# A change to a kernel

A Trainium2 kernel in Tile for eight cores. Each change is traced through the code before it is run; then its result is given, and at the end why.

## The inputs

From the reference program:

~~~python
kernel_name = 'mk_decoder_preln_d1_seqx_r4_526f86'
~~~

The reference program's inputs, by name, type and shape, before any split over the cores:

~~~text
x: bfloat16 [4, 512, 512]
ctx_2048: bfloat16 [4, 512, 512]
L0_attn_Wq: bfloat16 [512, 512]
L0_attn_Wk: bfloat16 [128, 512]
L0_attn_Wv: bfloat16 [128, 512]
L0_attn_Wo: bfloat16 [512, 512]
L0_ffn_w_gate: bfloat16 [2048, 512]
L0_ffn_w_up: bfloat16 [2048, 512]
L0_ffn_w_down: bfloat16 [512, 2048]
~~~

## The kernel

This version passes the check below.

~~~python
import numpy as np
from concourse import bass, mybir
from concourse.masks import make_identity
BF = mybir.dt.bfloat16
F32 = mybir.dt.float32
I8 = mybir.dt.int8
ACT = mybir.ActivationFunctionType
ALU = mybir.AluOpType
AX = mybir.AxisListType
MANUAL = {mybir.EngineType.PE}
GROUPS = [list(range(8))]
NEG = -1e30
MAGIC = 12582912.0
EPS = 1e-5
def input_shard_spec():
    c8 = ("core_a", "core_b", "hbm")
    return {
        "x": (("core_a", "core_b"), None, None),
        "ctx_2048": (("core_a", "core_b"), None, None),
        "L0_ffn_w_gate": (c8, None),
        "L0_ffn_w_up": (c8, None),
        "L0_ffn_w_down": (None, c8),
    }
def kernel(tc, ins, outs):
    nc = tc.nc
    out = outs[0]
    V, S, G, T_ = nc.vector, nc.scalar, nc.gpsimd, nc.tensor
    from contextlib import ExitStack
    with ExitStack() as es:
        cp = es.enter_context(tc.sbuf_pool(name="const", bufs=1))
        wk = es.enter_context(tc.sbuf_pool(name="work", bufs=2))
        w1 = es.enter_context(tc.sbuf_pool(name="work1", bufs=1))
        pp = es.enter_context(tc.sbuf_pool(name="probs", bufs=4))
        ps_x = es.enter_context(tc.psum_pool(name="ps_x", bufs=2))
        ps_s = es.enter_context(tc.psum_pool(name="ps_s", bufs=2))
        ps_o = es.enter_context(tc.psum_pool(name="ps_o", bufs=1))
        ps_m = es.enter_context(tc.psum_pool(name="ps_m", bufs=1))
        xn = cp.tile([128, 4, 512], BF, name="xn")
        for t in range(4):
            (nc.sync if t % 2 == 0 else nc.scalar).dma_start(
                out=xn[:, t], in_=ins["x"][0, t * 128:(t + 1) * 128, :])
        wnat = {}
        for n, q in (("L0_attn_Wq", nc.sync), ("L0_attn_Wk", nc.scalar), ("L0_attn_Wv", nc.scalar)):
            o = ins[n].shape[0]
            wnat[n] = cp.tile([128, o // 128, 512], BF, name=n)
            q.dma_start(out=wnat[n][:], in_=ins[n][:, :].rearrange("(t p) i -> p t i", p=128))
        fw = cp.tile([128, 3, 1024], BF, name="fw")
        nc.scalar.dma_start(out=fw[:, 0].rearrange("p (t i) -> p t i", t=2),
                            in_=ins["L0_ffn_w_gate"][:, :].rearrange("(t p) i -> p t i", p=128))
        nc.sync.dma_start(out=fw[:, 1].rearrange("p (t i) -> p t i", t=2),
                          in_=ins["L0_ffn_w_up"][:, :].rearrange("(t p) i -> p t i", p=128))
        nc.scalar.dma_start(out=fw[:, 2].rearrange("p (t i) -> p t i", t=4),
                            in_=ins["L0_ffn_w_down"][:, :].rearrange("(t p) i -> p t i", p=128))
        wo = cp.tile([128, 4, 512], BF, name="wo")
        nc.sync.dma_start(out=wo[:], in_=ins["L0_attn_Wo"][:, :].rearrange("(t p) i -> p t i", p=128))
        pid = nc.partition_id()
        par = pid % 2
        xo = cp.tile([128, 2, 512], BF, name="xo")
        co = cp.tile([128, 2, 512], BF, name="co")
        for dst, src in ((xo, ins["x"]), (co, ins["ctx_2048"])):
            v = src[0, :, :].rearrange("(t s w p) f -> s w p t f", t=2, s=2, w=2)
            for s in range(2):
                nc.sync.dma_start(out=dst[64 * s:64 * s + 64, :, :], in_=v[s, bass.ds(par, 1)])
        ident = cp.tile([128, 128], BF, name="ident")
        make_identity(nc, ident[:])
        nhalf = cp.tile([128, 4], F32, name="nhalf")
        G.memset(nhalf[:], -0.5)
        wqT = cp.tile([128, 4, 4, 8, 32], BF, name="wqT")
        V.memset(wqT[:].rearrange("p k j g d -> p (k j g d)").bitcast(F32), 0.0)
        wkT = cp.tile([128, 4, 8, 32], BF, name="wkT")
        V.memset(wkT[:].rearrange("p k g d -> p (k g d)").bitcast(F32), 0.0)
        ones = cp.tile([128, 128], F32, name="ones")
        V.memset(ones[:], 1.0)
        ones_b = cp.tile([128, 128], BF, name="ones_b")
        V.memset(ones_b[:], 1.0)
        d32 = cp.tile([128, 32], BF, name="d32")
        G.tensor_tensor(d32[:], ident[:, 0:32], ident[:, 32:64], ALU.add)
        G.tensor_tensor(d32[:], d32[:], ident[:, 64:96], ALU.add)
        G.tensor_tensor(d32[:], d32[:], ident[:, 96:128], ALU.add)
        big = cp.tile([128, 2, 192], BF, name="big")
        G.memset(big[:].rearrange("p a b -> p (a b)").bitcast(F32), 0.0)
        for i in range(4):
            v = big[32 * i:32 * i + 32]
            G.affine_select(out=v, in_=v, compare_op=ALU.is_ge, fill=NEG, base=64,
                            pattern=[[32, 2], [-1, 192]], channel_multiplier=1)
        def layernorm_stats(src, n, tag):
            st = wk.tile([128, n, 6], F32, name="st" + tag)
            mv = wk.tile([128, n, 2], F32, name="mv" + tag)
            rs = wk.tile([128, n], F32, name="rs" + tag)
            for t in range(n):
                V.bn_stats(st[:, t], src(t))
                V.bn_aggr(mv[:, t], st[:, t])
            G.tensor_scalar(rs[:], mv[:, :, 1], EPS, None, ALU.add)
            G.tensor_tensor(rs[:], rs[:], nhalf[:, 0:n], ALU.pow)
            return mv, rs
        xl = cp.tile([128, 4, 512], BF, name="xl")
        xlT = cp.tile([128, 4, 512], BF, name="xlT")
        bq = cp.tile([128, 192], BF, name="bq")
        mq = cp.tile([128, 512], BF, name="mq")
        e16 = cp.tile([1, 4, 32], BF, name="e16")
        onerow = cp.tile([1, 512], BF, name="onerow")
        mv, rs = layernorm_stats(lambda t: xn[:, t], 4, "a")
        sel = cp.tile([128, 2, 4, 64], BF, name="sel")
        G.memset(sel[:].rearrange("p a b c -> p (a b c)").bitcast(F32), 0.0)
        for rb in range(2):
            G.tensor_copy(sel[:, rb, :, 32 * rb:32 * rb + 32], d32[:].unsqueeze(1).to_broadcast([128, 4, 32]))
        mk = cp.tile([128, 2, 128], BF, name="mk")
        G.tensor_copy(mk[:], big[:, :, bass.ds(64 - par * 64, 128)])
        G.memset(e16[:], 0.0)
        G.memset(e16[:, :, 16:17], 1.0)
        G.memset(onerow[:], 1.0)
        mxh = [cp.tile([128, 2, 2, 2, 4, 32], BF, name="mxh%d" % T) for T in range(2)]
        for T in range(2):
            G.memset(mxh[T][:].rearrange("p a b c d e -> p (a b c d e)").bitcast(F32), 0.0)
        G.memset(bq[:].bitcast(F32), 0.0)
        for i in range(2):
            v = bq[64 * i:64 * i + 64]
            G.affine_select(out=v, in_=v, compare_op=ALU.is_ge, fill=NEG, base=64,
                            pattern=[[-1, 192]], channel_multiplier=1)
        G.memset(mq[:].bitcast(F32), 0.0)
        G.tensor_copy(mq[:, 384:512], bq[:, bass.ds(64 - par * 64, 128)])
        vp = cp.tile([128, 4, 8, 17], BF, name="vp")
        G.memset(vp[:, :, :, 16:17], 1.0)
        vT = cp.tile([128, 2, 4, 2, 65], BF, name="vT")
        G.memset(vT[:, :, :, :, 64:65], 1.0)
        for k in range(4):
            pt = ps_x.tile([128, 4, 128], BF, name="x")
            for ob in range(4):
                T_.transpose(pt[:, ob], wnat["L0_attn_Wq"][:, ob, k * 128:(k + 1) * 128], ident[:])
            S.copy(wqT[:, k, :, :, 0:16].rearrange("p j g d -> p g j d"),
                          pt[:].rearrange("p b (g j d) -> p (b g) j d", g=2, j=4))
        pt = ps_x.tile([128, 4, 128], BF, name="x")
        for k in range(4):
            T_.transpose(pt[:, k], wnat["L0_attn_Wk"][:, 0, k * 128:(k + 1) * 128], ident[:])
        S.copy(wkT[:, :, :, 0:16], pt[:].rearrange("p k (g d) -> p k g d", d=16))
        wvT = cp.tile([128, 4, 128], BF, name="wvT")
        pt = ps_x.tile([128, 4, 128], BF, name="x")
        for k in range(4):
            T_.transpose(pt[:, k], wnat["L0_attn_Wv"][:, 0, k * 128:(k + 1) * 128], ident[:])
        S.copy(wvT[:], pt[:])
        for t in range(4):
            V.tensor_scalar(xl[:, t], xn[:, t], mv[:, t, 0:1], rs[:, t:t + 1], ALU.subtract, ALU.mult)
            pt = ps_s.tile([128, 4, 128], BF, name="s")
            for k in range(4):
                T_.transpose(pt[:, k], xl[:, t, k * 128:(k + 1) * 128], ident[:])
            V.tensor_copy(xlT[:, :, t * 128:(t + 1) * 128], pt[:])
        qT = [cp.tile([128, 4, 4, 64], BF, name="qT%d" % s) for s in range(2)]
        kT = [cp.tile([128, 512], BF, name="kT%d" % s) for s in range(2)]
        own = xlT[:].rearrange("p k (t w q) -> p k t w q", t=4, w=2)
        def qk(s):
            pm = ps_m.tile([128, 512], F32, name="mm")
            for k in range(4):
                T_.matmul(pm[:], wkT[:, k, 4 * s:4 * s + 4, :], xlT[:, k, :], start=(k == 0), stop=False)
            T_.matmul(pm[:], e16[:].rearrange("p c d -> p (c d)"), onerow[:], start=False, stop=True)
            S.copy(kT[s][:], pm[:])
            yield
            pm = ps_s.tile([128, 4, 4, 64], F32, name="s")
            for jj in range(4):
                for k in range(4):
                    T_.matmul(pm[:, jj], wqT[:, k, jj, 4 * s:4 * s + 4, :], own[:, k, :, bass.ds(par, 1), :],
                              start=(k == 0), stop=(k == 3))
                if jj % 2:
                    (V.tensor_copy if jj == 1 else S.copy)(
                        qT[s][:, :, jj - 1:jj + 1, :].rearrange("p t j q -> p j t q"), pm[:, jj - 1:jj + 1])
                yield
        woT = cp.tile([128, 4, 512], BF, name="woT")
        def v_and_rest():
            pm = ps_m.tile([128, 4, 128], F32, name="mm")
            for t in range(4):
                for k in range(4):
                    T_.matmul(pm[:, t], xlT[:, k, t * 128:(t + 1) * 128], wvT[:, k], start=(k == 0), stop=(k == 3))
            S.copy(vp[:, :, :, 0:16], pm[:].rearrange("p t (g d) -> p t g d", d=16))
            yield
            for T in range(2):
                pt = ps_s.tile([128, 4, 128], BF, name="s")
                for nb in range(4):
                    T_.transpose(pt[:, nb], co[:, T, nb * 128:(nb + 1) * 128], ident[:])
                S.copy(vT[:, T, :, :, 0:64], pt[:].rearrange("p n (h c) -> p n h c", h=2))
                yield
            for k in range(4):
                pt = ps_s.tile([128, 4, 128], BF, name="s")
                for ob in range(4):
                    T_.transpose(pt[:, ob], wo[:, ob, k * 128:(k + 1) * 128], ident[:])
                S.copy(woT[:, k].rearrange("p (b o) -> p b o", b=4), pt[:])
                yield
        def max_pass(T, s, res):
            for t2 in range(2):
                t = 2 * T + t2
                W = (t + 1) * 128
                npk = 2 if t < 2 else 1
                for jp0 in range(0, 2, npk):
                    for c in range(4):
                        r = slice(32 * c, 32 * c + 32)
                        st = ps_x.tile([128, npk, W], F32, name="x")
                        for i in range(npk):
                            T_.matmul(st[:, i], qT[s][r, t, 2 * (jp0 + i):2 * (jp0 + i) + 2, :],
                                      kT[s][r, 0:W], start=True, stop=(T == 1))
                            for rb in range(2 if T == 0 else 0):
                                T_.matmul(st[:, i, W - 128:W], sel[r, rb, 0:2, :], mk[r, rb, :],
                                          start=False, stop=(rb == 1))
                        if T == 0:
                            V.tensor_reduce(mxh[T][:, s, t2, jp0:jp0 + npk, c, 16], st[:], axis=AX.X,
                                            op=ALU.max, negate=True)
                        else:
                            jk = wk.tile([128, 512], BF, name="jk")
                            V.tensor_tensor_reduce(jk[:, 0:W], st[:, 0], mq[:, 512 - W:512], -1.0, 3e38,
                                                   ALU.add, ALU.min, mxh[T][:, s, t2, jp0, c, 16:17])
                        yield
            q2 = wk.tile([128, 2, 4, 64], BF, name="q2_%d" % s)
            pt = ps_m.tile([128, 4, 128], BF, name="mm")
            for t2 in range(2):
                for jp in range(2):
                    T_.transpose(pt[:, t2 * 2 + jp], mxh[T][:, s, t2, jp].rearrange("p c d -> p (c d)"), ident[:])
            V.tensor_tensor(q2[:].rearrange("p t j q -> p (t j q)"), pt[:].rearrange("p a b -> p (a b)"),
                            qT[s][:, 2 * T:2 * T + 2].rearrange("p t j q -> p (t j q)"), ALU.add)
            res[s] = q2
            yield
        def exp_pass(T, s, res, on):
            q2 = res[s]
            ot = ps_o.tile([128, 4, 4, 17], F32, name="o")
            state = {"first": True}
            last = 2 * T + 1
            def pv(k, cs, pr):
                for i, c in enumerate(cs):
                    g = 4 * s + c
                    for j in range(4):
                        if k < last:
                            T_.matmul(ot[:, c, j, :], pr[:, i, j * 128:j * 128 + 128], vp[:, k, g, :],
                                      start=state["first"], stop=False, skip_group_check=True)
                        else:
                            T_.matmul(ot[64:128, c, j, :], pr[:, i, j * 64:j * 64 + 64], vp[:, k, g, :],
                                      start=False, stop=True, skip_group_check=True)
                        state["first"] = False
            pend = []
            for k in range(2 * T + 2):
                for c0 in range(0, 4, 2):
                    cs = (c0, c0 + 1)
                    rr = [slice(32 * c, 32 * c + 32) for c in cs]
                    ks = slice(k * 128, (k + 1) * 128)
                    st = ps_s.tile([128, 2, 512], F32, name="s")
                    pr = pp.tile([128, 2, 512], BF, name="p")
                    if k < last:
                        sv = st[:].rearrange("p i (j t q) -> p i j t q", j=4, t=2)
                        for i, r in enumerate(rr):
                            T_.matmul(sv[:, i], kT[s][r, ks], q2[r].rearrange("p t j q -> p j t q"),
                                      start=True, stop=(k < last - 1))
                        for rb in range(2 if k == last - 1 else 0):
                            for i, r in enumerate(rr):
                                T_.matmul(sv[:, i, :, 0, :], mk[r, rb, :], sel[r, rb], start=False, stop=(rb == 1))
                        S.activation(pr[:], st[:], ACT.Exp, scale=0.25)
                    else:
                        for i, r in enumerate(rr):
                            T_.matmul(st[:, i, 0:256], kT[s][r, ks], q2[r, 1], start=True, stop=False)
                        for rb in range(2):
                            for i, r in enumerate(rr):
                                T_.matmul(st[:, i, 0:256], mk[r, rb, :], sel[r, rb], start=False, stop=(rb == 1))
                        S.activation(pr[:, :, 0:256], st[:, :, 0:256], ACT.Exp, scale=0.25)
                    pend.append((k, cs, pr))
                    yield
                    if len(pend) > 2:
                        pv(*pend.pop(0))
                        yield
            while pend:
                pv(*pend.pop(0))
                yield
            ov = ot[:].rearrange("p c j d -> p (c j) d")
            rr = wk.tile([128, 16], F32, name="rr")
            V.reciprocal(rr[:], ov[:, :, 16])
            V.tensor_tensor(on[:, s * 256:(s + 1) * 256].rearrange("p (a d) -> p a d", d=16), ov[:, :, 0:16],
                            rr[:].unsqueeze(2).to_broadcast([128, 16, 16]), ALU.mult)
            yield
        x3 = cp.tile([128, 2, 512], F32, name="x3")
        def cross(T, on):
            pt = ps_m.tile([128, 4, 128], BF, name="mm")
            for k in range(4):
                T_.transpose(pt[:, k], on[:, k * 128:(k + 1) * 128], ident[:])
            oT = wk.tile([128, 4, 128], BF, name="oT")
            S.copy(oT[:], pt[:])
            yield
            pm = ps_m.tile([128, 512], F32, name="mm")
            for k in range(4):
                T_.matmul(pm[:], oT[:, k], woT[:, k], start=(k == 0), stop=(k == 3))
            x2 = wk.tile([128, 512], F32, name="x2")
            V.tensor_tensor(x2[:], pm[:], xo[:, T], ALU.add)
            mv, rs = layernorm_stats(lambda _: x2[:], 1, "b")
            qx = wk.tile([128, 512], BF, name="qx")
            V.tensor_scalar(qx[:], x2[:], mv[:, 0, 0:1], rs[:, 0:1], ALU.subtract, ALU.mult)
            yield
            yield
            yield
            rs2 = [slice(0, 64), slice(64, 128)]
            nm = wk.tile([128, 2, 4], F32, name="nm")
            dg = w1.tile([128, 2, 4, 128], BF, name="dg")
            for mb in range(4):
                sts = [ps_x.tile([128, 512], F32, name="x") for _ in range(2)]
                for hh in range(2):
                    T_.matmul(sts[hh][:], qx[rs2[hh], mb * 128:(mb + 1) * 128], co[rs2[hh], T, :], start=True, stop=True)
                for hh in range(2):
                    V.tensor_reduce(nm[:, hh, mb:mb + 1], sts[hh][:], axis=AX.X, op=ALU.max, negate=True)
                    V.tensor_scalar(dg[:, hh, mb], ident[:], nm[:, hh, mb:mb + 1], None, ALU.mult)
                yield
            prs = []
            for nb in range(4):
                st = ps_s.tile([128, 2, 512], F32, name="s")
                pr = pp.tile([128, 2, 512], BF, name="p")
                for hh in range(2):
                    T_.matmul(st[:, hh], co[rs2[hh], T, nb * 128:(nb + 1) * 128], qx[rs2[hh], :], start=True, stop=False)
                for hh in range(2):
                    T_.matmul(st[:, hh], ones_b[:], dg[:, hh], start=False, stop=True)
                S.activation(pr[:], st[:], ACT.Exp, scale=0.125)
                prs.append(pr)
                yield
            rn = wk.tile([128, 4, 2, 64], BF, name="rn")
            for hh in range(2):
                ot = ps_o.tile([128, 4, 65], F32, name="o")
                for mb in range(4):
                    for nb in range(4):
                        T_.matmul(ot[:, mb], prs[nb][:, hh, mb * 128:mb * 128 + 128], vT[:, T, nb, hh],
                                  start=(nb == 0), stop=(nb == 3))
                rx = wk.tile([128, 4], F32, name="rx")
                V.reciprocal(rx[:], ot[:, :, 64])
                V.tensor_tensor(rn[:, :, hh], ot[:, :, 0:64], rx[:].unsqueeze(2).to_broadcast([128, 4, 64]), ALU.mult)
                yield
            pt = ps_m.tile([128, 4, 128], BF, name="mm")
            for mb in range(4):
                T_.transpose(pt[:, mb], rn[:, mb].rearrange("p h c -> p (h c)"), ident[:])
            V.tensor_tensor(x3[:, T], x2[:], pt[:].rearrange("p a b -> p (a b)"), ALU.add)
            yield
        wq_all = cp.tile([128, 3, 8, 1024], BF, name="wq_all")
        wq_mine = cp.tile([128, 3, 1024], BF, name="wq_mine")
        fwT = cp.tile([128, 3, 1024], BF, name="fwT")
        asum = cp.tile([128, 4], F32, name="asum")
        G.memset(asum[:], 0.0)
        tot_all = cp.tile([128, 8, 4], F32, name="tot_all")
        wsc = cp.tile([128, 4], F32, name="wsc")
        thr = cp.tile([128, 2, 4], F32, name="thr")
        def w_sum():
            junk = w1.tile([128, 1024], BF, name="junk")
            for m in range(3):
                S.activation(junk[:], fw[:, m], ACT.Abs, accum_out=asum[:, m:m + 1])
            pm = ps_m.tile([128, 4], F32, name="mm")
            T_.matmul(pm[:], ones[:], asum[:], start=True, stop=True)
            tot = cp.tile([128, 4], F32, name="tot")
            V.tensor_copy(tot[:], pm[:])
            with tc.collective(replica_groups=GROUPS, shared_outs=[tot_all[:]], sems=1, stream="tot") as cc:
                (recv,) = cc.sems
                inc = cc.remote_dma_broadcast_einops(tot_all[:], tot[:], remote_sem=recv, repeat="R p f -> S p R f")
                cc.wait_inc(recv, inc, acquire=[tot_all[:]])
            yield
        def w_transpose():
            for m in range(3):
                if m < 2:
                    pt = ps_s.tile([128, 4, 2, 128], BF, name="s")
                    for k in range(4):
                        for ob in range(2):
                            T_.transpose(pt[:, k, ob], fw[:, m, ob * 512 + k * 128:ob * 512 + (k + 1) * 128], ident[:])
                else:
                    pt = ps_s.tile([128, 2, 4, 128], BF, name="s")
                    for ii in range(2):
                        for ob in range(4):
                            T_.transpose(pt[:, ii, ob], fw[:, m, ob * 256 + ii * 128:ob * 256 + (ii + 1) * 128], ident[:])
                S.copy(fwT[:, m], pt[:].rearrange("p a b c -> p (a b c)"))
                yield
        def w_ternary():
            V.tensor_reduce(wsc[:], tot_all[:].rearrange("p r f -> p f r"), axis=AX.X, op=ALU.add)
            V.tensor_scalar(wsc[:], wsc[:], 1.0 / 1048576.0, EPS, ALU.mult, ALU.add)
            V.tensor_scalar(thr[:, 0], wsc[:], 0.5, None, ALU.mult)
            V.tensor_scalar(thr[:, 1], wsc[:], -0.5, None, ALU.mult)
            for m in range(3):
                neg = w1.tile([128, 1024], BF, name="neg")
                V.tensor_scalar(neg[:], fwT[:, m], thr[:, 1, m:m + 1], None, ALU.is_lt)
                V.tensor_scalar(wq_mine[:, m], fwT[:, m], thr[:, 0, m:m + 1], None, ALU.is_gt)
                V.tensor_tensor(wq_mine[:, m], wq_mine[:, m], neg[:], ALU.subtract)
                with tc.collective(replica_groups=GROUPS, shared_outs=[wq_all[:, m]], sems=1, stream="w%d" % m) as cc:
                    (recv,) = cc.sems
                    inc = cc.remote_dma_broadcast_einops(wq_all[:, m], wq_mine[:, m], remote_sem=recv,
                                                         repeat="R p f -> S p R f")
                    cc.wait_inc(recv, inc, acquire=[wq_all[:, m]])
                yield
        def ffn(T):
            mv, rs = layernorm_stats(lambda _: x3[:, T], 1, "c")
            xl3 = w1.tile([128, 512], F32, name="xl3")
            V.tensor_scalar(xl3[:], x3[:, T], mv[:, 0, 0:1], rs[:, 0:1], ALU.subtract, ALU.mult)
            sc = wk.tile([128, 8], F32, name="sc")
            V.tensor_reduce(sc[:, 0:1], xl3[:], axis=AX.X, op=ALU.max, apply_absolute_value=True)
            V.tensor_scalar(sc[:, 1:2], sc[:, 0:1], 1.0 / 127.0, EPS, ALU.mult, ALU.add)
            V.reciprocal(sc[:, 2:3], sc[:, 1:2])
            xq8 = wk.tile([128, 512], I8, name="xq8")
            xq = wk.tile([128, 512], BF, name="xq")
            V.tensor_scalar(xq8[:], xl3[:], sc[:, 2:3], None, ALU.mult)
            V.tensor_copy(xq[:], xq8[:])
            V.tensor_scalar(sc[:, 3:4], sc[:, 1:2], wsc[:, 0:1], 0.5, ALU.mult, ALU.mult)
            V.scalar_tensor_tensor(sc[:, 4:5], sc[:, 1:2], wsc[:, 1:2], sc[:, 3:4], ALU.mult, ALU.mult)
            yield
            pt = ps_m.tile([128, 4, 128], BF, name="mm")
            for k in range(4):
                T_.transpose(pt[:, k], xq[:, k * 128:(k + 1) * 128], ident[:])
            xqT = wk.tile([128, 4, 128], BF, name="xqT")
            S.copy(xqT[:], pt[:])
            h = wk.tile([128, 4, 512], BF, name="h")
            am = wk.tile([128, 4], F32, name="am")
            for oc in range(4):
                gu = []
                st2 = ps_s.tile([128, 2, 512], F32, name="s")
                for m in range(2):
                    st = st2[:, m]
                    w = wq_all[:, m].rearrange("p r (k o) -> p k r o", k=4)
                    for k in range(4):
                        T_.matmul(st, xqT[:, k], w[:, k, 2 * oc:2 * oc + 2, :], start=(k == 0), stop=(k == 3))
                    gu.append(st)
                th = w1.tile([128, 512], F32, name="th")
                S.activation(th[:], gu[0], ACT.Tanh, scale=sc[:, 3:4])
                a = wk.tile([128, 512], F32, name="a")
                V.scalar_tensor_tensor(a[:], th[:], 1.0, gu[0], ALU.add, ALU.mult)
                V.scalar_tensor_tensor(h[:, oc], a[:], sc[:, 4:5], gu[1], ALU.mult, ALU.mult)
                V.tensor_reduce(am[:, oc:oc + 1], h[:, oc], axis=AX.X, op=ALU.max, apply_absolute_value=True)
                yield
            V.tensor_reduce(sc[:, 5:6], am[:], axis=AX.X, op=ALU.max)
            V.tensor_scalar(sc[:, 6:7], sc[:, 5:6], 1.0 / 127.0, EPS, ALU.mult, ALU.add)
            V.reciprocal(sc[:, 7:8], sc[:, 6:7])
            dsc = wk.tile([128, 1], F32, name="dsc")
            V.tensor_scalar(dsc[:], sc[:, 6:7], wsc[:, 2:3], None, ALU.mult)
            hqT = wk.tile([128, 16, 128], BF, name="hqT")
            pm = ps_o.tile([128, 512], F32, name="o")
            for oc in range(5):
                if oc < 4:
                    h8 = wk.tile([128, 512], I8, name="h8")
                    hq = wk.tile([128, 512], BF, name="hq")
                    V.tensor_scalar(h8[:], h[:, oc], sc[:, 7:8], None, ALU.mult)
                    (G if oc % 2 else V).tensor_copy(hq[:], h8[:])
                    pt = ps_x.tile([128, 4, 128], BF, name="x")
                    for k in range(4):
                        T_.transpose(pt[:, k], hq[:, k * 128:(k + 1) * 128], ident[:])
                    S.copy(hqT[:, oc * 4:oc * 4 + 4], pt[:])
                if oc > 0:
                    for i in range(oc * 4 - 4, oc * 4):
                        T_.matmul(pm[:], hqT[:, i], wq_all[:, 2, i // 2, (i % 2) * 512:(i % 2) * 512 + 512],
                                  start=(i == 0), stop=(i == 15))
                yield
            y = wk.tile([128, 512], BF, name="y")
            V.scalar_tensor_tensor(y[:], pm[:], dsc[:], x3[:, T], ALU.mult, ALU.add)
            ya = w1.tile([128, 8, 512], BF, name="ya")
            with tc.collective(replica_groups=GROUPS, shared_outs=[ya[:]], sems=1, stream="y%d" % T) as cc:
                (recv,) = cc.sems
                inc = cc.remote_dma_broadcast_einops(ya[:], y[:], remote_sem=recv, repeat="R p f -> S p R f")
                cc.wait_inc(recv, inc, acquire=[ya[:]])
            ov = out[:, :, :].rearrange("b (t s w p) f -> t s p b w f", t=2, s=2, w=2)
            yv = ya[:].rearrange("p (b w) f -> p b w f", w=2)
            for s in range(2):
                for w in range(2):
                    (nc.sync if s == 0 else nc.scalar).dma_start(out=ov[T, s][:, :, w, :],
                                                                 in_=yv[64 * s:64 * s + 64, :, w, :])
            yield
        def run(*streams):
            while True:
                for i, (g, n) in enumerate(streams):
                    for _ in range(n):
                        try:
                            next(g)
                        except StopIteration:
                            if i == 0:
                                return
                            break
        def seq(*gens):
            for g in gens:
                yield from g
        on = [wk.tile([128, 512], BF, name="on") for _ in range(2)]
        q2a, q2b = {}, {}
        with tc.manual_schedule(engines=MANUAL):
            pro = seq(qk(0), qk(1), v_and_rest(), w_sum(), w_transpose())
            for _ in range(5):
                next(pro)
            run((seq(max_pass(0, 0, q2a)), 2), (pro, 2))
            m01 = max_pass(0, 1, q2a)
            for _ in pro:
                next(m01, None)
            e00 = exp_pass(0, 0, q2a, on[0])
            run((m01, 1), (e00, 1))
            m10 = max_pass(1, 0, q2b)
            run((e00, 1), (m10, 1))
            run((exp_pass(0, 1, q2a, on[0]), 1), (m10, 1))
            wt = w_ternary()
            run((wt, 1), (m10, 1))
            run((m10, 1))
            x0 = cross(0, on[0])
            m11 = max_pass(1, 1, q2b)
            e10 = exp_pass(1, 0, q2b, on[1])
            run((m11, 1), (e10, 1))
            run((e10, 1), (x0, 1))
            run((exp_pass(1, 1, q2b, on[1]), 2), (x0, 1))
            f0 = ffn(0)
            x1 = cross(1, on[1])
            run((x0, 1))
            run((x1, 1), (f0, 1))
            run((f0, 1))
            run((ffn(1), 1))
~~~

## The check

Each version is built for the chip and then run in the instruction-level simulator with its race detector on. The run must end, and the outputs must be finite and agree with the reference within bounds. A version can fail by a data race, a semaphore race, a deadlock, NaN or inf, wrong values, a read of memory that it has not written, or a refusal by the build. The simulator fills memory that was never written with NaN and refuses most reads of bytes that still belong to an earlier tile. Tile gives a tile its slot at its first write; tiles of one tag take their slots in the order in which the code first writes them, while other ready work may be reordered; a deadlock over slots is found when the kernel is built.

## Change 1, to the kernel above

~~~diff
--- before.py
+++ after.py
@@ -30,7 +30,7 @@
         cp = es.enter_context(tc.sbuf_pool(name="const", bufs=1))
         wk = es.enter_context(tc.sbuf_pool(name="work", bufs=2))
         w1 = es.enter_context(tc.sbuf_pool(name="work1", bufs=1))
-        pp = es.enter_context(tc.sbuf_pool(name="probs", bufs=4))
+        pp = es.enter_context(tc.sbuf_pool(name="probs", bufs=5))
         ps_x = es.enter_context(tc.psum_pool(name="ps_x", bufs=2))
         ps_s = es.enter_context(tc.psum_pool(name="ps_s", bufs=2))
         ps_o = es.enter_context(tc.psum_pool(name="ps_o", bufs=1))
@@ -73,16 +73,10 @@
         V.memset(ones[:], 1.0)
         ones_b = cp.tile([128, 128], BF, name="ones_b")
         V.memset(ones_b[:], 1.0)
-        d32 = cp.tile([128, 32], BF, name="d32")
-        G.tensor_tensor(d32[:], ident[:, 0:32], ident[:, 32:64], ALU.add)
-        G.tensor_tensor(d32[:], d32[:], ident[:, 64:96], ALU.add)
-        G.tensor_tensor(d32[:], d32[:], ident[:, 96:128], ALU.add)
-        big = cp.tile([128, 2, 192], BF, name="big")
-        G.memset(big[:].rearrange("p a b -> p (a b)").bitcast(F32), 0.0)
-        for i in range(4):
-            v = big[32 * i:32 * i + 32]
-            G.affine_select(out=v, in_=v, compare_op=ALU.is_ge, fill=NEG, base=64,
-                            pattern=[[32, 2], [-1, 192]], channel_multiplier=1)
+        cm = cp.tile([128, 4], F32, name="cm")
+        G.memset(cm[:], 0.0)
+        for c in range(4):
+            G.memset(cm[32 * c:32 * c + 32, c:c + 1], 1.0)
         def layernorm_stats(src, n, tag):
             st = wk.tile([128, n, 6], F32, name="st" + tag)
             mv = wk.tile([128, n, 2], F32, name="mv" + tag)
@@ -93,25 +87,19 @@
             G.tensor_scalar(rs[:], mv[:, :, 1], EPS, None, ALU.add)
             G.tensor_tensor(rs[:], rs[:], nhalf[:, 0:n], ALU.pow)
             return mv, rs
-        xl = cp.tile([128, 4, 512], BF, name="xl")
+        xl = xn
         xlT = cp.tile([128, 4, 512], BF, name="xlT")
-        bq = cp.tile([128, 192], BF, name="bq")
-        mq = cp.tile([128, 512], BF, name="mq")
         e16 = cp.tile([1, 4, 32], BF, name="e16")
         onerow = cp.tile([1, 512], BF, name="onerow")
         mv, rs = layernorm_stats(lambda t: xn[:, t], 4, "a")
-        sel = cp.tile([128, 2, 4, 64], BF, name="sel")
-        G.memset(sel[:].rearrange("p a b c -> p (a b c)").bitcast(F32), 0.0)
-        for rb in range(2):
-            G.tensor_copy(sel[:, rb, :, 32 * rb:32 * rb + 32], d32[:].unsqueeze(1).to_broadcast([128, 4, 32]))
-        mk = cp.tile([128, 2, 128], BF, name="mk")
-        G.tensor_copy(mk[:], big[:, :, bass.ds(64 - par * 64, 128)])
         G.memset(e16[:], 0.0)
         G.memset(e16[:, :, 16:17], 1.0)
         G.memset(onerow[:], 1.0)
         mxh = [cp.tile([128, 2, 2, 2, 4, 32], BF, name="mxh%d" % T) for T in range(2)]
         for T in range(2):
             G.memset(mxh[T][:].rearrange("p a b c d e -> p (a b c d e)").bitcast(F32), 0.0)
+        bq = cp.tile([128, 192], BF, name="bq")
+        mq = cp.tile([128, 512], BF, name="mq")
         G.memset(bq[:].bitcast(F32), 0.0)
         for i in range(2):
             v = bq[64 * i:64 * i + 64]
@@ -119,6 +107,9 @@
                             pattern=[[-1, 192]], channel_multiplier=1)
         G.memset(mq[:].bitcast(F32), 0.0)
         G.tensor_copy(mq[:, 384:512], bq[:, bass.ds(64 - par * 64, 128)])
+        mk = mq[:, 384:512]
+        sel = cp.tile([128, 4, 64], BF, name="sel")
+        G.tensor_copy(sel[:], ident[:, 0:64].unsqueeze(1).to_broadcast([128, 4, 64]))
         vp = cp.tile([128, 4, 8, 17], BF, name="vp")
         G.memset(vp[:, :, :, 16:17], 1.0)
         vT = cp.tile([128, 2, 4, 2, 65], BF, name="vT")
@@ -145,14 +136,18 @@
                 T_.transpose(pt[:, k], xl[:, t, k * 128:(k + 1) * 128], ident[:])
             V.tensor_copy(xlT[:, :, t * 128:(t + 1) * 128], pt[:])
         qT = [cp.tile([128, 4, 4, 64], BF, name="qT%d" % s) for s in range(2)]
-        kT = [cp.tile([128, 512], BF, name="kT%d" % s) for s in range(2)]
+        kT = [cp.tile([128, 4, 512], BF, name="kT%d" % s) for s in range(2)]
         own = xlT[:].rearrange("p k (t w q) -> p k t w q", t=4, w=2)
         def qk(s):
             pm = ps_m.tile([128, 512], F32, name="mm")
             for k in range(4):
                 T_.matmul(pm[:], wkT[:, k, 4 * s:4 * s + 4, :], xlT[:, k, :], start=(k == 0), stop=False)
             T_.matmul(pm[:], e16[:].rearrange("p c d -> p (c d)"), onerow[:], start=False, stop=True)
-            S.copy(kT[s][:], pm[:])
+            for c in range(4):
+                if c % 2:
+                    V.tensor_scalar(kT[s][:, c], pm[:], cm[:, c:c + 1], None, ALU.mult)
+                else:
+                    S.activation(kT[s][:, c], pm[:], ACT.Copy, scale=cm[:, c:c + 1])
             yield
             pm = ps_s.tile([128, 4, 4, 64], F32, name="s")
             for jj in range(4):
@@ -190,14 +185,12 @@
                 npk = 2 if t < 2 else 1
                 for jp0 in range(0, 2, npk):
                     for c in range(4):
-                        r = slice(32 * c, 32 * c + 32)
                         st = ps_x.tile([128, npk, W], F32, name="x")
                         for i in range(npk):
-                            T_.matmul(st[:, i], qT[s][r, t, 2 * (jp0 + i):2 * (jp0 + i) + 2, :],
-                                      kT[s][r, 0:W], start=True, stop=(T == 1))
-                            for rb in range(2 if T == 0 else 0):
-                                T_.matmul(st[:, i, W - 128:W], sel[r, rb, 0:2, :], mk[r, rb, :],
-                                          start=False, stop=(rb == 1))
+                            T_.matmul(st[:, i], qT[s][:, t, 2 * (jp0 + i):2 * (jp0 + i) + 2, :],
+                                      kT[s][:, c, 0:W], start=True, stop=(T == 1))
+                            if T == 0:
+                                T_.matmul(st[:, i, W - 128:W], sel[:, 0:2, :], mk, start=False, stop=True)
                         if T == 0:
                             V.tensor_reduce(mxh[T][:, s, t2, jp0:jp0 + npk, c, 16], st[:], axis=AX.X,
                                             op=ALU.max, negate=True)
@@ -235,29 +228,26 @@
             for k in range(2 * T + 2):
                 for c0 in range(0, 4, 2):
                     cs = (c0, c0 + 1)
-                    rr = [slice(32 * c, 32 * c + 32) for c in cs]
                     ks = slice(k * 128, (k + 1) * 128)
                     st = ps_s.tile([128, 2, 512], F32, name="s")
                     pr = pp.tile([128, 2, 512], BF, name="p")
                     if k < last:
                         sv = st[:].rearrange("p i (j t q) -> p i j t q", j=4, t=2)
-                        for i, r in enumerate(rr):
-                            T_.matmul(sv[:, i], kT[s][r, ks], q2[r].rearrange("p t j q -> p j t q"),
+                        for i, c in enumerate(cs):
+                            T_.matmul(sv[:, i], kT[s][:, c, ks], q2[:].rearrange("p t j q -> p j t q"),
                                       start=True, stop=(k < last - 1))
-                        for rb in range(2 if k == last - 1 else 0):
-                            for i, r in enumerate(rr):
-                                T_.matmul(sv[:, i, :, 0, :], mk[r, rb, :], sel[r, rb], start=False, stop=(rb == 1))
+                        for i in range(2 if k == last - 1 else 0):
+                            T_.matmul(sv[:, i, :, 0, :], mk, sel[:], start=False, stop=True)
                         S.activation(pr[:], st[:], ACT.Exp, scale=0.25)
                     else:
-                        for i, r in enumerate(rr):
-                            T_.matmul(st[:, i, 0:256], kT[s][r, ks], q2[r, 1], start=True, stop=False)
-                        for rb in range(2):
-                            for i, r in enumerate(rr):
-                                T_.matmul(st[:, i, 0:256], mk[r, rb, :], sel[r, rb], start=False, stop=(rb == 1))
+                        for i, c in enumerate(cs):
+                            T_.matmul(st[:, i, 0:256], kT[s][:, c, ks], q2[:, 1], start=True, stop=False)
+                        for i in range(2):
+                            T_.matmul(st[:, i, 0:256], mk, sel[:], start=False, stop=True)
                         S.activation(pr[:, :, 0:256], st[:, :, 0:256], ACT.Exp, scale=0.25)
                     pend.append((k, cs, pr))
                     yield
-                    if len(pend) > 2:
+                    if len(pend) > 1:
                         pv(*pend.pop(0))
                         yield
             while pend:
@@ -299,35 +289,38 @@
                     V.tensor_reduce(nm[:, hh, mb:mb + 1], sts[hh][:], axis=AX.X, op=ALU.max, negate=True)
                     V.tensor_scalar(dg[:, hh, mb], ident[:], nm[:, hh, mb:mb + 1], None, ALU.mult)
                 yield
-            prs = []
-            for nb in range(4):
-                st = ps_s.tile([128, 2, 512], F32, name="s")
-                pr = pp.tile([128, 2, 512], BF, name="p")
-                for hh in range(2):
-                    T_.matmul(st[:, hh], co[rs2[hh], T, nb * 128:(nb + 1) * 128], qx[rs2[hh], :], start=True, stop=False)
-                for hh in range(2):
-                    T_.matmul(st[:, hh], ones_b[:], dg[:, hh], start=False, stop=True)
-                S.activation(pr[:], st[:], ACT.Exp, scale=0.125)
-                prs.append(pr)
-                yield
+            ots = [ps_x.tile([128, 4, 65], F32, name="x") for _ in range(2)]
+            prev = None
+            for nb in range(5):
+                if nb < 4:
+                    st = ps_s.tile([128, 2, 512], F32, name="s")
+                    pr = pp.tile([128, 2, 512], BF, name="p")
+                    for hh in range(2):
+                        T_.matmul(st[:, hh], co[rs2[hh], T, nb * 128:(nb + 1) * 128], qx[rs2[hh], :], start=True, stop=False)
+                    for hh in range(2):
+                        T_.matmul(st[:, hh], ones_b[:], dg[:, hh], start=False, stop=True)
+                    S.activation(pr[:], st[:], ACT.Exp, scale=0.125)
+                    yield
+                if nb > 0:
+                    for hh in range(2):
+                        for mb in range(4):
+                            T_.matmul(ots[hh][:, mb], prev[:, hh, mb * 128:mb * 128 + 128], vT[:, T, nb - 1, hh],
+                                      start=(nb == 1 and mb == 0), stop=(nb == 4), skip_group_check=True)
+                    yield
+                prev = pr
             rn = wk.tile([128, 4, 2, 64], BF, name="rn")
             for hh in range(2):
-                ot = ps_o.tile([128, 4, 65], F32, name="o")
-                for mb in range(4):
-                    for nb in range(4):
-                        T_.matmul(ot[:, mb], prs[nb][:, hh, mb * 128:mb * 128 + 128], vT[:, T, nb, hh],
-                                  start=(nb == 0), stop=(nb == 3))
+                ot = ots[hh]
                 rx = wk.tile([128, 4], F32, name="rx")
                 V.reciprocal(rx[:], ot[:, :, 64])
                 V.tensor_tensor(rn[:, :, hh], ot[:, :, 0:64], rx[:].unsqueeze(2).to_broadcast([128, 4, 64]), ALU.mult)
-                yield
+            yield
             pt = ps_m.tile([128, 4, 128], BF, name="mm")
             for mb in range(4):
                 T_.transpose(pt[:, mb], rn[:, mb].rearrange("p h c -> p (h c)"), ident[:])
             V.tensor_tensor(x3[:, T], x2[:], pt[:].rearrange("p a b -> p (a b)"), ALU.add)
             yield
         wq_all = cp.tile([128, 3, 8, 1024], BF, name="wq_all")
-        wq_mine = cp.tile([128, 3, 1024], BF, name="wq_mine")
         fwT = cp.tile([128, 3, 1024], BF, name="fwT")
         asum = cp.tile([128, 4], F32, name="asum")
         G.memset(asum[:], 0.0)
@@ -368,12 +361,13 @@
             V.tensor_scalar(thr[:, 1], wsc[:], -0.5, None, ALU.mult)
             for m in range(3):
                 neg = w1.tile([128, 1024], BF, name="neg")
+                pos = w1.tile([128, 1024], BF, name="pos")
                 V.tensor_scalar(neg[:], fwT[:, m], thr[:, 1, m:m + 1], None, ALU.is_lt)
-                V.tensor_scalar(wq_mine[:, m], fwT[:, m], thr[:, 0, m:m + 1], None, ALU.is_gt)
-                V.tensor_tensor(wq_mine[:, m], wq_mine[:, m], neg[:], ALU.subtract)
+                V.tensor_scalar(pos[:], fwT[:, m], thr[:, 0, m:m + 1], None, ALU.is_gt)
+                V.tensor_tensor(fwT[:, m], pos[:], neg[:], ALU.subtract)
                 with tc.collective(replica_groups=GROUPS, shared_outs=[wq_all[:, m]], sems=1, stream="w%d" % m) as cc:
                     (recv,) = cc.sems
-                    inc = cc.remote_dma_broadcast_einops(wq_all[:, m], wq_mine[:, m], remote_sem=recv,
+                    inc = cc.remote_dma_broadcast_einops(wq_all[:, m], fwT[:, m], remote_sem=recv,
                                                          repeat="R p f -> S p R f")
                     cc.wait_inc(recv, inc, acquire=[wq_all[:, m]])
                 yield
@@ -467,30 +461,30 @@
         on = [wk.tile([128, 512], BF, name="on") for _ in range(2)]
         q2a, q2b = {}, {}
         with tc.manual_schedule(engines=MANUAL):
-            pro = seq(qk(0), qk(1), v_and_rest(), w_sum(), w_transpose())
-            for _ in range(5):
+            for _ in seq(qk(0), w_sum()):
+                pass
+            m00, m01 = max_pass(0, 0, q2a), max_pass(0, 1, q2a)
+            pro = seq(qk(1), v_and_rest(), w_transpose())
+            run((m00, 2), (pro, 1))
+            for _ in range(2):
                 next(pro)
-            run((seq(max_pass(0, 0, q2a)), 2), (pro, 2))
-            m01 = max_pass(0, 1, q2a)
-            for _ in pro:
-                next(m01, None)
             e00 = exp_pass(0, 0, q2a, on[0])
-            run((m01, 1), (e00, 1))
+            run((m01, 1), (e00, 1), (pro, 1))
             m10 = max_pass(1, 0, q2b)
-            run((e00, 1), (m10, 1))
-            run((exp_pass(0, 1, q2a, on[0]), 1), (m10, 1))
+            run((e00, 1), (m10, 1), (pro, 1))
+            run((pro, 1), (m10, 1))
             wt = w_ternary()
-            run((wt, 1), (m10, 1))
-            run((m10, 1))
-            x0 = cross(0, on[0])
+            run((exp_pass(0, 1, q2a, on[0]), 1), (m10, 1), (wt, 1))
+            run((m10, 1), (wt, 1))
+            run((wt, 1))
+            x0, x1 = cross(0, on[0]), cross(1, on[1])
+            f0, f1 = ffn(0), ffn(1)
             m11 = max_pass(1, 1, q2b)
             e10 = exp_pass(1, 0, q2b, on[1])
             run((m11, 1), (e10, 1))
             run((e10, 1), (x0, 1))
-            run((exp_pass(1, 1, q2b, on[1]), 2), (x0, 1))
-            f0 = ffn(0)
-            x1 = cross(1, on[1])
-            run((x0, 1))
+            run((exp_pass(1, 1, q2b, on[1]), 1), (x0, 1))
+            run((x0, 1), (x1, 1))
             run((x1, 1), (f0, 1))
             run((f0, 1))
-            run((ffn(1), 1))
+            run((f1, 1))
~~~

### Trace

1. Hunks in order.
 - `probs` goes from 4 to 5 buffers.
 - `d32` and `big` go; `cm` [128,4] F32 arrives.
 - `xl` becomes `xn`.
 - `bq`/`mq` move down; old `sel`/`mk` go.
 - `mk` becomes `mq[:, 384:512]`; `sel` becomes [128,4,64].
 - `kT` becomes [128,4,512], filled by four masked copies.
 - `max_pass`/`exp_pass` contract over 128 partitions with one mask matmul; the `pend` limit falls to 1.
 - `cross` accumulates in two `ps_x` tiles `ots`, no longer in `ps_o`.
 - `wq_mine` goes; `fwT` is overwritten and broadcast; `pos` is added.
 - The schedule is rewritten.

2. Space. Growth per partition: 2 KiB (`probs`), 6 KiB (`kT`), 2 KiB (`pos`), little for `cm`. Removed: 4 KiB (`xl`), 6 KiB (`wq_mine`), and over 1.5 KiB in `big`, `mk`, `sel`, `d32`. The total shrinks. PSUM: `ps_x` 2 banks, `ps_s` 2 x 2, `ps_o` 1, `ps_m` 1, hence 8. An `ots` tile is 4*65*4 = 1040 bytes, one bank.

3. Does `xl = xn` destroy data needed later? `layernorm_stats` reads all four `xn[:, t]` before the loop, and the loop writes `xl[:, t]` from the same elements. Residuals use `xo`. No other reader remains.

4. Is the new mask right? `affine_select` keeps where 64 + p' - col >= 0, p' in 0..63. `mk` column j is bq column 64 - 64*par + j, masked when j > p' + 64*par, the causal rule for query p' of the own half. `sel[p, a, q]` is `ident[p, q]`: one at p == q below 64, zero for p from 64 to 127. In `max_pass`, `sel[:, 0:2, :]` stationary gives 128 rows (j q), row q receiving `mk[q, :]`. In `exp_pass`, `mk` stationary gives mk[q, key] at column (j q). The upper 64 rows of `mk` hold finite -1e30 or 0, times zero. The output `sv[:, i, :, 0, :]` is [128,4,64], matching `sel[:]`.

5. Is masked `kT` equal to the old row slices? `cm[32c:32c+32, c]` is 1 and the rest 0, written by GpSimd memsets before use. `kT[s][:, c]` keeps the 32 rows of group c, including row 16 of ones from `e16`. With `qT` or `q2` over 128 rows, other groups contribute zero times finite values. `q2` has every row: `mxh` was zeroed and `qT` fills the rest. The copies are VectorE `tensor_scalar` and ScalarE Copy with a [128,1] scale, PSUM in and SBUF out. The Trainium skill's ScalarE page gives ACTIVATE scales as per-partition pointers. Both engines read one bank; Tile serializes a same-bank pair.

6. PSUM flags in the passes. T=0 `max_pass`: each i starts, then adds its mask before the next i starts in the shared bank; finished data stays. `exp_pass`: i=0 and i=1 are 2 KiB apart, separate banks, so starting both before masking is safe. For T=1, k=0,1 have `stop=True` and no mask; k=2 masks t=0; k=3 masks the half tile.

7. `ots` flags. At nb=1, mb=0 has `start=True`, clearing the bank's bits over 128 partitions; mb=1..3 then find clear bits and overwrite. At nb=2..4 all add. The Trainium skill's PSUM page describes this idiom: first flag only on the first matmul, disjoint columns. `prev` at nb=1 is `pr` of nb=0, and at nb=4 `pr` of nb=3, matching `vT[..., nb - 1, hh]`.

8. Schedule start. `qk(0)` and `w_sum` finish. `max_pass(0,0)` has 8+1 yields; at two per round it ends in round 5, after 9, and `pro` has advanced 4: `kT[1]` and jj 0..2. Two `next(pro)` give jj 3 and `vp`. So `qT[1]`, `kT[1]` and `vp` are written before `m01` and `e00`. `qk` holds one `ps_s` slot over yields, but only `m00` runs beside it, which uses `ps_x` and `ps_m`.

9. `m01`, `e00`, `pro`: `m01` has 9 yields; `e00` has 4 + 3 + 1 + 1 = 9; `pro` has 2 + 4 + 3 = 9 left. All reach their last yield, so `fwT`, `woT` and `vT` are written. The next two `run` calls return at once. `exp_pass(0,1)` takes 9 rounds, with `wt` doing its 3 steps and `m10` 9 of 17; `m10` finishes next. `w_ternary` reads `tot_all` after `w_sum`'s wait and overwrites `fwT[:, m]` only after `neg` and `pos` are formed.

10. Can PE deadlock because `ots` holds both `ps_x` slots? `m11` and `e10` each have 17 yields, so `e10` is done and the next `run` returns without moving `x0`. `exp_pass(1,1)` gives `x0` 17 steps. Its yields: 1 `oT`, 2-4, 5-8 for mb, 9, 10, 11 (first `ots` write), 12-16, 17 after `rn`. Meanwhile only `exp_pass` runs, with no "x" tile. At step 17 `ots` has been read out.

11. Same question for `x1` with `ffn(0)`. `x1` enters with one step done; in round r it makes yield r+1 and `f0` yield r. `f0` writes "x" tiles in steps 6..9, hence rounds 6..9. `x1` first writes `ots` at yield 11, round 10. The `tile()` calls come in round 8, but the slot comes at first write. Round 10 of `f0` is oc=4, with no "x" tile. `f0` holds `ps_o` over rounds 7..10, and `x1` no longer uses `ps_o`. `sts` at yields 5..8 are read before the next group and hold nothing across PE order. No cycle.

12. `probs` slots: in `exp_pass(1,1)` beside `x0`, pv of item m follows the scores of item m+1 on both streams, so about four tiles live against five. `dg`, one buffer, is last read at yield 14 of `x0`, before `x1` writes it. `f1` starts after `x1` has written `x3[:, 1]`.

13. Weighing: every suspicion closed. The riskiest access is `ots` over both `ps_x` slots beside `ffn(0)`; it closes because `if oc < 4:` makes its last "x" tile in round 9, one before the first `ots` write. A smaller doubt is the builder's treatment of Copy with a pointer scale. The forecast is a pass.

Verdict before the run: it passes the check (chance of passing: 87 in 100).

### Result

The version passed the check.

## Why change 1 passed

A near version deadlocked:

~~~text
concourse.bass_interp.DeadlockException: Deadlock detected!
Tile ya_1672 (needed by I-1674, InstRemoteDMABroadcastHostgenTriggerAnt from kernel.py::433) is waiting for a slot of tag 'ya' (without tag= or offset=, a tile's tag is its name) of pool 'work1' (bufs=1); all of that tag's slots are held by ya_1455.
Tile p_1122 (needed by I-1127, InstActivation from kernel.py::300) is waiting for a slot of tag 'p' (without tag= or offset=, a tile's tag is its name) of pool 'probs' (bufs=4); all of that tag's slots are held by p_1086, p_1093, p_1108, p_1115.
[cut]
~~~

From that version to this one:

~~~diff
--- before.py
+++ after.py
@@ -31,5 +31,5 @@
         wk = es.enter_context(tc.sbuf_pool(name="work", bufs=2))
         w1 = es.enter_context(tc.sbuf_pool(name="work1", bufs=1))
-        pp = es.enter_context(tc.sbuf_pool(name="probs", bufs=4))
+        pp = es.enter_context(tc.sbuf_pool(name="probs", bufs=5))
         ps_x = es.enter_context(tc.psum_pool(name="ps_x", bufs=2))
         ps_s = es.enter_context(tc.psum_pool(name="ps_s", bufs=2))
@@ -248,5 +248,5 @@
                     pend.append((k, cs, pr))
                     yield
-                    if len(pend) > 2:
+                    if len(pend) > 1:
                         pv(*pend.pop(0))
                         yield
@@ -290,26 +290,30 @@
                     V.tensor_scalar(dg[:, hh, mb], ident[:], nm[:, hh, mb:mb + 1], None, ALU.mult)
                 yield
-            prs = []
-            for nb in range(4):
-                st = ps_s.tile([128, 2, 512], F32, name="s")
-                pr = pp.tile([128, 2, 512], BF, name="p")
-                for hh in range(2):
-                    T_.matmul(st[:, hh], co[rs2[hh], T, nb * 128:(nb + 1) * 128], qx[rs2[hh], :], start=True, stop=False)
-                for hh in range(2):
-                    T_.matmul(st[:, hh], ones_b[:], dg[:, hh], start=False, stop=True)
-                S.activation(pr[:], st[:], ACT.Exp, scale=0.125)
-                prs.append(pr)
-                yield
+            ots = [ps_x.tile([128, 4, 65], F32, name="x") for _ in range(2)]
+            prev = None
+            for nb in range(5):
+                if nb < 4:
+                    st = ps_s.tile([128, 2, 512], F32, name="s")
+                    pr = pp.tile([128, 2, 512], BF, name="p")
+                    for hh in range(2):
+                        T_.matmul(st[:, hh], co[rs2[hh], T, nb * 128:(nb + 1) * 128], qx[rs2[hh], :], start=True, stop=False)
+                    for hh in range(2):
+                        T_.matmul(st[:, hh], ones_b[:], dg[:, hh], start=False, stop=True)
+                    S.activation(pr[:], st[:], ACT.Exp, scale=0.125)
+                    yield
+                if nb > 0:
+                    for hh in range(2):
+                        for mb in range(4):
+                            T_.matmul(ots[hh][:, mb], prev[:, hh, mb * 128:mb * 128 + 128], vT[:, T, nb - 1, hh],
+                                      start=(nb == 1 and mb == 0), stop=(nb == 4), skip_group_check=True)
+                    yield
+                prev = pr
             rn = wk.tile([128, 4, 2, 64], BF, name="rn")
             for hh in range(2):
-                ot = ps_o.tile([128, 4, 65], F32, name="o")
-                for mb in range(4):
-                    for nb in range(4):
-                        T_.matmul(ot[:, mb], prs[nb][:, hh, mb * 128:mb * 128 + 128], vT[:, T, nb, hh],
-                                  start=(nb == 0), stop=(nb == 3))
+                ot = ots[hh]
                 rx = wk.tile([128, 4], F32, name="rx")
                 V.reciprocal(rx[:], ot[:, :, 64])
                 V.tensor_tensor(rn[:, :, hh], ot[:, :, 0:64], rx[:].unsqueeze(2).to_broadcast([128, 4, 64]), ALU.mult)
-                yield
+            yield
             pt = ps_m.tile([128, 4, 128], BF, name="mm")
             for mb in range(4):
~~~

The `probs` slots could most easily have broken, where `run((exp_pass(1, 1, q2b, on[1]), 1), (x0, 1))` interleaves two users of tag `p`.

Near version: `len(pend) > 2` lets `exp_pass` hold three tiles, and `cross` read none of its four until all were written. With `bufs=4`, the tiles asked for up to round 11 leave the sixth and seventh `exp_pass` tiles (the seventh taking the slot that the fifth's `pv` frees in round 12) and `cross`'s first two as the holders. `cross`'s third exp waits: it is `p_1122`, since line 300 of the near version is `S.activation(pr[:], st[:], ACT.Exp, scale=0.125)` and the spacing of the printed tile numbers matches this order. Its unread score tile keeps one `ps_s` slot and that of `cross`'s fourth exp the other; the eighth score group of `exp_pass` needs one of them; the `pv` that would free a `p` tile comes later in the manual PE order. That closes the cycle. The `ya` wait is likely downstream.

Now each stream consumes tile m right after the scores of m+1. Counted by round (10, 12, 14), at most four tiles are live, against five slots. `ots` accumulates in two `ps_x` banks meanwhile; the PSUM page allows one first flag per bank with disjoint columns.

The deciding rule, from message and code: a slot must be freed by work that precedes, in PE order, every matmul that waits on that slot, directly or through another engine. Each of the three differing hunks alone: not run.

On a chip. No chip run of this version is shown, and a pass in the simulator leaves that open.

The trace in hindsight. The forecast was right, and step 12 decided it: "about four tiles live against five" recounts to a maximum of exactly four (two per stream, in rounds 10, 12 and 14).

Step 11: "`f0` holds `ps_o` over rounds 7..10" is false. The matmuls fill `pm` in rounds 7 to 10, but the `y` line reads it in round 11, so the bank is held into round 11. The conclusion stands, since `x1` no longer uses `ps_o`.

Step 13 ranked `ots` as the riskiest access; the near run puts the danger at `p`, which step 12 had closed with an approximate count. The result settles, for the checker, the doubt over Copy with a pointer scale.

To carry over. When two generators interleaved under a manual PE order share a pool tag, count the tiles each holds before its first consuming matmul, round by round, and check that the consumer that frees a slot precedes on PE every matmul that waits for that slot, directly or through another engine.
